# A change to a kernel

A Trainium2 kernel in raw Bass. Each change is traced through the code before it is run; then its result is given, and at the end why.

## The reference

~~~python
import numpy as np
import jax
import jax.numpy as jnp
def _softmax(x, axis=-1):
    return jax.nn.softmax(x, axis=axis)
def _gelu(x):
    return jax.nn.gelu(x, approximate=True)
def _silu(x):
    return jax.nn.silu(x)
def _sigmoid(x):
    return jax.nn.sigmoid(x)
def _layernorm(x, axis=-1, eps=1e-05):
    m = jnp.mean(x, axis=axis, keepdims=True)
    v = jnp.var(x, axis=axis, keepdims=True)
    return (x - m) / jnp.sqrt(v + eps)
def _scatter_add(tgt, idx, src, axis=0):
    return tgt.at[idx].add(src)
def _segment_sum(src, seg, n):
    return jax.ops.segment_sum(src, seg, n)
kernel_name = 'mk_gnn_preln_d2_gnn_r8_fe1c5e'
def setup_inputs(seed: int=0):
    np.random.seed(seed)
    _w = jnp.asarray
    def _rec_inputs():
        import jax
        import jax.numpy as jnp
        _gk = jax.random.key(seed)
        x = -0.0003713 + 1 * jax.random.normal(jax.random.fold_in(_gk, 1), (6250, 128), jnp.float32)
        _s = jax.random.randint(jax.random.fold_in(_gk, 2), (100000,), 0, 6250, jnp.int32)
        _d = jax.random.randint(jax.random.fold_in(_gk, 3), (100000,), 0, 6250, jnp.int32)
        _loop = jnp.arange(6250, dtype=jnp.int32)
        src = jnp.concatenate([_s, _d, _loop])
        dst = jnp.concatenate([_d, _s, _loop])
        _o = jnp.argsort(dst, stable=True)
        src = src[_o]
        dst = dst[_o]
        edge_attr_128 = 9.41057e-06 + 1 * jax.random.normal(jax.random.fold_in(_gk, 13), (206250, 128), jnp.float32)
        return (x, src, dst, edge_attr_128)
    x, src, dst, edge_attr_128 = _rec_inputs()
    def _L0_gnn_setup():
        import jax, jax.numpy as jnp
        import numpy as np
        N_NODES = 12500
        N_EDGES = 200000
        D_IN = 128
        D_OUT = 128
        BN_EPS = 1e-05
        key = jax.random.key(seed)
        ks = jax.random.split(key, 6)
        X = jax.random.normal(ks[0], (N_NODES, D_IN), dtype=jnp.float32)
        W = jax.random.normal(ks[1], (D_OUT, D_IN), dtype=jnp.float32) * (1.0 / np.sqrt(D_IN))
        b = jax.random.normal(ks[2], (D_OUT,), dtype=jnp.float32) * 0.01
        gamma = jnp.ones((D_OUT,), dtype=jnp.float32)
        beta = jnp.zeros((D_OUT,), dtype=jnp.float32)
        src = jax.random.randint(ks[3], (N_EDGES,), 0, N_NODES, dtype=jnp.int64 if jax.config.read('jax_enable_x64') else jnp.int32)
        dst = jax.random.randint(ks[4], (N_EDGES,), 0, N_NODES, dtype=jnp.int64 if jax.config.read('jax_enable_x64') else jnp.int32)
        return {'X': X, 'W': W, 'b': b, 'gamma': gamma, 'beta': beta, 'src': src, 'dst': dst}
    _L0_gnn_all = _L0_gnn_setup()
    _L0_gnn_in = {k: v for k, v in _L0_gnn_all.items() if k in ('W', 'b', 'gamma', 'beta')}
    del _L0_gnn_all
    def _L1_gnn_setup():
        import jax, jax.numpy as jnp
        import numpy as np
        N_NODES = 12500
        N_EDGES = 200000
        N_GRAPHS = 64
        D_X = 128
        D_E = 128
        D_U = 128
        HIDDEN = 128
        OUT = 128
        IN_SIZE = D_X + D_E + D_U
        key = jax.random.key(seed)
        ks = jax.random.split(key, 10)
        x = jax.random.normal(ks[0], (N_NODES, D_X), dtype=jnp.float32)
        edge_index = jax.random.randint(ks[1], (2, N_EDGES), 0, N_NODES, dtype=jnp.int64)
        edge_attr = jax.random.normal(ks[2], (N_EDGES, D_E), dtype=jnp.float32)
        u = jax.random.normal(ks[3], (N_GRAPHS, D_U), dtype=jnp.float32)
        batch = jnp.sort(jax.random.randint(ks[4], (N_NODES,), 0, N_GRAPHS, dtype=jnp.int64))
        W1 = jax.random.normal(ks[5], (IN_SIZE, HIDDEN), dtype=jnp.float32) * (1.0 / np.sqrt(IN_SIZE))
        b1 = jnp.zeros((HIDDEN,), dtype=jnp.float32)
        W2 = jax.random.normal(ks[6], (HIDDEN, HIDDEN), dtype=jnp.float32) * (1.0 / np.sqrt(HIDDEN))
        b2 = jnp.zeros((HIDDEN,), dtype=jnp.float32)
        W3 = jax.random.normal(ks[7], (HIDDEN, OUT), dtype=jnp.float32) * (1.0 / np.sqrt(HIDDEN))
        b3 = jnp.zeros((OUT,), dtype=jnp.float32)
        return {'x': x, 'edge_index': edge_index, 'edge_attr': edge_attr, 'u': u, 'batch': batch, 'W1': W1, 'b1': b1, 'W2': W2, 'b2': b2, 'W3': W3, 'b3': b3}
    _L1_gnn_all = _L1_gnn_setup()
    _L1_gnn_in = {k: v for k, v in _L1_gnn_all.items() if k in ('u', 'W1', 'b1', 'W2', 'b2', 'W3', 'b3')}
    del _L1_gnn_all
    return {'x': x, 'src': src, 'dst': dst, 'edge_attr_128': edge_attr_128, 'L0_gnn_W': _L0_gnn_in['W'], 'L0_gnn_b': _L0_gnn_in['b'], 'L0_gnn_gamma': _L0_gnn_in['gamma'], 'L0_gnn_beta': _L0_gnn_in['beta'], 'L1_gnn_u': _L1_gnn_in['u'], 'L1_gnn_W1': _L1_gnn_in['W1'], 'L1_gnn_b1': _L1_gnn_in['b1'], 'L1_gnn_W2': _L1_gnn_in['W2'], 'L1_gnn_b2': _L1_gnn_in['b2'], 'L1_gnn_W3': _L1_gnn_in['W3'], 'L1_gnn_b3': _L1_gnn_in['b3']}
def reference(x, src, dst, edge_attr_128, L0_gnn_W, L0_gnn_b, L0_gnn_gamma, L0_gnn_beta, L1_gnn_u, L1_gnn_W1, L1_gnn_b1, L1_gnn_W2, L1_gnn_b2, L1_gnn_W3, L1_gnn_b3):
    import jax
    import jax.numpy as jnp
    def _L0_gnn_ref(X, W, b, gamma, beta, src, dst):
        import jax, jax.numpy as jnp
        import numpy as np
        N_NODES = 12500
        N_EDGES = 200000
        D_IN = 128
        D_OUT = 128
        BN_EPS = 1e-05
        H = X @ W.T + b
        mu = jnp.mean(H, axis=0)
        var = jnp.mean(jnp.square(H - mu), axis=0)
        H = (H - mu) * jax.lax.rsqrt(var + BN_EPS) * gamma + beta
        n = X.shape[0]
        ones = jnp.ones(dst.shape, dtype=H.dtype)
        deg_hat = 1.0 + jax.ops.segment_sum(ones, dst, num_segments=n)
        dinv = jax.lax.rsqrt(deg_hat)
        norm = dinv[src] * dinv[dst]
        msg = H[src] * norm[:, None]
        out = jax.ops.segment_sum(msg, dst, num_segments=n)
        out = out + H * (dinv * dinv)[:, None]
        return jax.nn.relu(out)
    def _L1_gnn_ref(x, edge_index, edge_attr, u, batch, W1, b1, W2, b2, W3, b3):
        import jax, jax.numpy as jnp
        import numpy as np
        N_NODES = 12500
        N_EDGES = 200000
        N_GRAPHS = 64
        D_X = 128
        D_E = 128
        D_U = 128
        HIDDEN = 128
        OUT = 128
        IN_SIZE = D_X + D_E + D_U
        edge_dst = edge_index[1]
        agg = jax.ops.segment_sum(edge_attr, edge_dst, num_segments=x.shape[0])
        model_in = jnp.concatenate([x, agg, u[batch]], axis=1)
        h = jax.nn.relu(model_in @ W1 + b1)
        h = jax.nn.relu(h @ W2 + b2)
        return h @ W3 + b3
    edge_index = jnp.stack([src, dst])
    batch0 = jnp.zeros((6250,), jnp.int32)
    h = jnp.maximum(_layernorm(x, axis=-1), 0.0)
    x = x + _L0_gnn_ref(h, L0_gnn_W, L0_gnn_b, L0_gnn_gamma, L0_gnn_beta, src, dst)
    h = jnp.maximum(_layernorm(x, axis=-1), 0.0)
    x = x + _L1_gnn_ref(h, edge_index, edge_attr_128, L1_gnn_u, batch0, L1_gnn_W1, L1_gnn_b1, L1_gnn_W2, L1_gnn_b2, L1_gnn_W3, L1_gnn_b3)
    return x
_drawn_inputs = setup_inputs
def setup_inputs(seed=0):
    import zlib
    import numpy as np
    out = dict(_drawn_inputs(seed))
    spreads = {'L0_gnn_gamma': (1.0, 0.6),
     'L0_gnn_beta': (0.0, 0.1),
     'L1_gnn_b1': (0.0, 0.345),
     'L1_gnn_b2': (0.0, 0.1),
     'L1_gnn_b3': (0.0, 0.1)}
    factors = {'L0_gnn_b': 8.0}
    for name, (base, spread) in spreads.items():
        noise = np.random.default_rng([zlib.crc32(name.encode()), seed]).standard_normal(out[name].shape)
        drawn = base * np.exp(spread * noise) if base else spread * noise
        out[name] = jnp.asarray(drawn.astype(out[name].dtype))
    for name, factor in factors.items():
        out[name] = (out[name] * factor).astype(out[name].dtype)
    return out
~~~

## The kernel

This version passes the check below. Parts that the changes do not touch are left out, as marked.

~~~python
import math
from contextlib import ExitStack
import concourse.bass as bass
from concourse import mybir
F32 = mybir.dt.float32
F32R = mybir.dt.float32r
BF16 = mybir.dt.bfloat16
F16 = mybir.dt.float16
I32 = mybir.dt.int32
I16 = mybir.dt.int16
ALU = mybir.AluOpType
ACT = mybir.ActivationFunctionType
AX = mybir.AxisListType
P = 128
GT = 5
GE = GT * P
CG = 4
CT = CG * GT
W = 32
WT = 6
CP = CT * WT
WC = 96
R = 3
# ... lines 24 to 27 left out
def gnn_kernel(nc, x, src, dst, edge_attr, w_gcn, b_gcn, gamma, beta, u, w1, b1, w2, b2, w3, b3, out):
    N, D = x.shape
    E = src.shape[0]
# ... lines 31 to 33 left out
    CHUNKS = -(-NB // BC)
    FB = N // P
    TAILN = N - FB * P
    S = -(-E // (R * CT * P))
    STEPS = S + 1
    GLESS = (0, 1, 15)
    GN = STEPS - len(GLESS)
    GB = S * CG
    CC = R * S
    FULL = E // GE
    AW = N + WC
    KEYS = NB * WT
    DN = 2 * STEPS
# ... lines 47 to 57 left out
    with ExitStack() as ctx:
        def sb(name, shape, dt=F32, scope=ctx):
            return scope.enter_context(nc.sbuf_tensor(name, shape, dt))
        def bank(name, shape, scope):
            return scope.enter_context(nc.psum_tensor(name, shape, F32))
        def sem(name, scope):
            return scope.enter_context(nc.semaphore(name))
        def chained(v, steps):
            count = [0]
            def link(ins):
                count[0] += 1
                ins.then_inc(steps, 1)
                v.wait_ge(steps, count[0])
            return link
        dinv = sb("dinv", [P, NB])
        acc = sb("acc", [P, 2, AW])
        rel = sb("rel", [P, R, GT, GB], I16)
        drel = sb("drel", [P, DN * CG, GT], I16)
# ... lines 76 to 81 stand in the diff
        slot_now = sb("slot_now", [P, R, S])
        dense_now = sb("dense_now", [CP, DN])
        chunk_start = sb("chunk_start", [1, STEPS, R])
# ... lines 85 to 87 left out
        iota_c = sb("iota_c", [P, WC])
        iota_w = sb("iota_w", [P, W])
# ... lines 90 to 95 left out
        def layer_norm_stats(v, link, stats, mean, var, rstd, shift, var_ready, root_ready, norm_ready, meanwhile=None):
# ... lines 97 to 103 left out
            v.scalar_tensor_tensor(out=var[:], in0=rstd[:], scalar=1.0 / P, in1=shift[:],
                                   op0=ALU.mult, op1=ALU.add).then_inc(var_ready, 1)
# ... lines 106 to 109 left out
            v.scalar_tensor_tensor(out=shift[:], in0=mean[:], scalar=-1.0, in1=rstd[:],
                                   op0=ALU.mult, op1=ALU.mult).then_inc(norm_ready, 1)
# ... lines 112 to 114 left out
        def flat(tile):
            return tile[:].rearrange("p g t -> p (g t)")
        def find_scale(v, link):
            v.scalar_tensor_tensor(out=size[:, 0:1], in0=GAMMA, scalar=-1.0, in1=GAMMA, op0=ALU.mult, op1=ALU.max)
            link(v.scalar_tensor_tensor(out=size[:, 1:2], in0=BETA, scalar=-1.0, in1=BETA, op0=ALU.mult, op1=ALU.max))
            link(v.scalar_tensor_tensor(out=size[:, 0:1], in0=size[:, 0:1], scalar=math.sqrt(N) * 1.01,
                                        in1=size[:, 1:2], op0=ALU.mult, op1=ALU.add))
            link(v.tensor_scalar(size[:, 0:1], size[:, 0:1], 1e-25, None, ALU.max))
            link(v.tensor_single_scalar(size[:, 0:1].bitcast(I32), size[:, 0:1].bitcast(I32), 0x7f800000, ALU.bitwise_and))
            link(v.tensor_scalar(size[:, 1:2], size[:, 0:1], 2.0 ** -14, None, ALU.mult))
            link(v.reciprocal(size[:, 2:3], size[:, 1:2]))
# ... lines 126 to 131 stand in the diff
        HOTS = 4
        drel_last = sb("drel_last", [P, GB, GT], I16, degree)
        iota_deg = sb("iota_deg", [P, WT, CT], I16, degree)
        iota_node = sb("iota_node", [CP, P, S], F16, degree)
        ones_col = sb("ones_col", [P, 1], BF16, degree)
        deg_node = sb("deg_node", [CP, CC], scope=degree)
        node_int = sb("node_int", [CP, 2, CC], I32, degree)
        node_low = sb("node_low", [CP, CC], F16, degree)
        node_block = sb("node_block", [CP, CC], F16, degree)
        tally = sb("tally", [CP, CC], F16, degree)
# ... lines 142 to 144 left out
        hot_ready, counted, low_made, placed_deg, deg_step = (
            sem(f"deg_{n}", degree) for n in "hot counted low_made placed step".split())
        BATCHES = CC // DB
        def make_hot(v, b):
# ... lines 149 to 154 left out
            v.tensor_tensor(hot[b % HOTS][:], offsets.unsqueeze(2).to_broadcast(whole),
                            iota_deg[:].unsqueeze(1).to_broadcast(whole), ALU.is_equal).then_inc(hot_ready, 1)
# ... lines 157 to 170 left out
        def weigh_blocks(v, r):
            whole = [CP, NB, S]
            v.tensor_tensor(block_hot[:, r], block_hot[:, r], tally[:, r * S:(r + 1) * S].unsqueeze(1)
                            .to_broadcast(whole), ALU.mult).then_inc(low_made, 1)
# ... lines 175 to 193 left out
        with ExitStack() as scope:
            raw_d, raw_s = (sb(n, [GB, R, GE], I32, scope) for n in ("raw_d", "raw_s"))
            edge_f, grow, drow = (sb(n, [GB, R, GE], scope=scope) for n in ("edge_f", "grow", "drow"))
# ... lines 197 to 207 left out
            tile_min = sb("tile_min", [GB, R, GT], scope=scope)
# ... lines 209 to 232 left out
            ps_x = bank("ps_x", [P, 512], scope)
            ps_y = bank("ps_y", [P, 512], scope)
            (eps_ok, counting, dst_in, src_in, w_in, zeroed, ident_ok, consts, pen_ok, split, lows_ok, tiles_ok, groups_ok, turned,
             turn_read, lims, chosen, by_ok, rows_t, chunks_ok, slots_t, dve_step, pool_step, var_ok, root_ok, norm_ok,
             w_turned, wg_ready, h_ready, h_turned, ht_ready, lin_ready, lin_saved, bn_ok, minus_ok) = (sem(n, scope) for n in
# ... lines 238 to 246 left out
            TURNS = 4 * R + 1
# ... lines 248 to 250 left out
            x_in = [sem(f"x_in{k}", scope) for k in range(X_PARTS + 1)]
            with nc.Block() as block:
                @block.sync
                def _(sp):
# ... lines 255 to 264 left out
                    sp.dma_start(xs[:, 0:XB, :], x_full[:, 0:XB, :]).then_inc(x_in[0], 16)
                    sp.dma_start(w_raw[:], w_gcn).then_inc(w_in, 16)
                    for k, vec in enumerate((b_gcn, gamma, beta, b1, b2)):
                        sp.dma_start(cols[:, k:k + 1], vec.rearrange("(p a) -> p a", a=1)).then_inc(w_in, 16)
                    sp.dma_start(U, u[0:1, :].rearrange("a p -> p a")).then_inc(w_in, 16)
                    sp.wait_ge(zeroed, 1)
                    sp.dma_start(xs[0:TAILN, FB, :], x[FB * P:N, :]).then_inc(x_in[X_PARTS], 16)
# ... lines 272 to 275 left out
                    sp.wait_ge(dst_in, 16 * ROW_LOADS)
                    sp.wait_ge(src_in, 16 * ROW_LOADS)
                    for k in range(X_PARTS + 1):
                        sp.wait_ge(x_in[k], 16)
                    sp.wait_ge(w_in, 16 * W_LOADS)
                @block.gpsimd
                def _(pool):
# ... lines 283 to 291 left out
                    for first, fill in ((last, NOWHERE), (last + OVER, 0.0), (last + GE, NOWHERE)):
                        ins = pool.affine_select(out=pen[:], in_=pen[:], compare_op=ALU.is_ge, fill=fill,
                                                 base=first - 1, pattern=[[-1, GE]], channel_multiplier=-GE)
# ... lines 295 to 301 stand in the diff
                                  allow_small_or_imprecise_dtypes=True).then_inc(consts, 1)
                    pool.memset(ones_row[:], 1.0).then_inc(consts, 1)
                    pool.memset(ones_col[:], 1.0).then_inc(consts, 1)
                    pool.wait_ge(chosen, 1)
                    pool.wait_ge(lims, 1)
                    for r in range(R):
                        whole = [GB, CG, W]
                        pool.tensor_tensor(by_slot[:, r], in_chunk[:].unsqueeze(2).to_broadcast(whole),
                                           lim[:, r:r + 1].unsqueeze(2).to_broadcast(whole), ALU.mult)
# ... lines 311 to 334 left out
                def _(v):
# ... lines 336 to 351 left out
                    v.tensor_reduce(tile_min[:], edge_f[:].rearrange("g r (t e) -> g r t e", t=GT), AX.X, ALU.min)
                    link(v.tensor_reduce(tile_max[:], raw_d[:].rearrange("g r (t e) -> g r t e", t=GT), AX.X, ALU.max))
                    v.tensor_reduce(lim[:, 0:R], tile_min[:], AX.X, ALU.min)
                    v.tensor_reduce(lim[:, R:2 * R], tile_max[:], AX.X, ALU.max)
                    v.tensor_reduce(minus_lim[:], tile_min[:], AX.X, ALU.min, negate=True).then_inc(minus_ok, 1)
                    link(v.tensor_tensor(tile_span[:], tile_max[:], tile_min[:], ALU.subtract))
                    v.tensor_tensor(group_span[:], lim[:, R:2 * R], lim[:, 0:R], ALU.subtract)
                    link(v.tensor_reduce(widest[:, 0:1], tile_span[:], AX.XY, ALU.max))
                    link(v.tensor_reduce(widest[:, 1:2], group_span[:], AX.X, ALU.max))
                    link(v.tensor_scalar(widest[:, 1:2], widest[:, 1:2], float(WT), None, ALU.mult))
# ... lines 362 to 372 stand in the diff
                        v.wait_ge(x_in[k], 16)
                        for b in range(k * XB, (k + 1) * XB):
# ... lines 375 to 379 left out
                    def first_hots():
                        v.wait_ge(turn_read, R)
# ... lines 382 to 390 left out
                    v.tensor_copy(chunk_start[:, 0:S, 0], by_step[:, :, 0]).then_inc(chunks_ok, 1)
                    v.tensor_reduce(span_row[:, 0:1], high_rows[:, R * GB:(R + 1) * GB], AX.X, ALU.max).then_inc(chunks_ok, 1)
                    def normalize(c):
                        if c >= HELD_H:
                            v.wait_ge(h_turned, c - HELD_H + 1)
                        for k in range(width(c)):
                            n = c * BC + k
                            ins = v.tensor_scalar(h_ring[:, c % HELD_H, k, :], xs[:, n, :], rstd[:, n:n + 1],
                                                  shift[:, n:n + 1], ALU.mult, ALU.add)
# ... lines 400 to 406 left out
                        ins = v.tensor_single_scalar(lo_row[:, k, :].bitcast(I32), raw_s[:, r, :], P - 1, ALU.bitwise_and)
                    ins.then_inc(split, 1)
# ... lines 409 to 424 stand in the diff
                    normalize(2)
                    normalize(3)
                    v.tensor_copy(chunk_start[:, 0:S, 2], by_step[:, :, 2])
                    v.tensor_copy(chunk_start[:, S, 0:1], by_step[:, GN, 1:2])
                    v.tensor_copy(chunk_start[:, S, 2:3], by_step[:, GN + 1, 1:2])
                    for k, first in enumerate(GLESS):
                        last = (GLESS + (STEPS,))[k + 1]
                        if last > first + 1:
                            v.tensor_copy(chunk_start[:, first + 1:last, 1], by_step[:, first - k:last - k - 1, 1])
# ... lines 434 to 468 left out
                    weigh_degrees(v, link, ps_y)
                    for c in range(CHUNKS - 6, CHUNKS):
# ... lines 471 to 476 stand in the diff
                def _(act):
                    def save_turn(k):
# ... lines 479 to 481 left out
                        if R <= k < 2 * R:
                            act.copy(rel[:, k - R], rows[:, 0:GT, 0:GB]).then_inc(turn_read, 1)
# ... lines 484 to 498 left out
                        ins.then_inc(turn_read, 1)
# ... lines 500 to 528 left out
                def _(pe):
                    def turn_rows(k):
                        if 2 <= k < 2 * R:
                            pe.wait_ge(turn_read, k - 1)
                        elif k > 2 * R:
                            pe.wait_ge(turn_read, k)
# ... lines 535 to 555 left out
                    for k in range(R):
                        pe.wait_ge(tiles_ok, k + 1)
# ... lines 558 to 582 left out
                    def turn_h(c):
# ... lines 584 to 586 left out
                        else:
                            pe.wait_ge(turn_read, 2 * R)
# ... lines 589 to 617 left out
        passes = nc.snap(span // (W * WT) + 1)
        chunk_passes = nc.snap(chunk_span // WC + 1)
        with ExitStack() as scope:
            ps_tally = bank("ps_tally", [P, 512], scope)
            ps_degree = bank("ps_degree", [P, 512], scope)
            with nc.If(passes > 1):
                with nc.Fori(1, passes):
                    with nc.Block() as block:
                        @block.vector
                        def _(v):
                            for s in (hot_ready, counted, low_made, placed_deg, deg_step):
                                v.sem_clear(s)
                            v.tensor_scalar(iota_deg[:], iota_deg[:], float(WT), None, ALU.add)
                            v.tensor_scalar(deg_node[:], deg_node[:], float(WT), None, ALU.add)
                    with nc.Block() as block:
                        @block.vector
                        def _(v):
                            link = chained(v, deg_step)
                            low_nodes(v, link)
                            for b in range(BATCHES):
                                make_hot(v, b)
                            for r in range(R):
                                make_low(v, r)
                                ins = make_blocks(v, r)
                            link(ins)
                            weigh_degrees(v, link, ps_tally)
                            v.wait_ge(placed_deg, R)
                            v.tensor_tensor(dinv[:], dinv[:], ps_degree[:, 0:NB], ALU.add)
                        @block.tensor
                        def _(pe):
                            for b in range(BATCHES):
                                count(pe, b, ps_tally)
# ... lines 650 to 655 stand in the diff
            scaled = sb("scaled", [P, ROWS, NC], scope=scope)
            ps_rows = [bank(f"ps_rows{k}", [P, BC, P], scope) for k in range(ROWS)]
            ps_self = [bank(f"ps_self{k}", [P, NC], scope) for k in range(2)]
            (deg_root, dinv_ok, bn_link, affine, scaled_ok, h_back, row_ready, high_ready, low_ready, self_turned,
# ... lines 660 to 666 stand in the diff
                    pool.wait_ge(affine, 1)
                    for c in range(CHUNKS):
                        n = width(c) * P
                        if c >= ROWS:
                            pool.wait_ge(h_back, c - ROWS + 1)
                        pool.tensor_scalar(scaled[:, c % ROWS, 0:n], h_t[:, c * NC:c * NC + n], bn[:, 4:5], bn[:, 6:7],
                                           ALU.mult, ALU.add).then_inc(scaled_ok, 1)
                    pool.memset(acc[:, 0, NB * P:], 0.0)
                @block.tensor
                def _(pe):
                    def turn_self(c):
                        pe.wait_ge(row_ready, c + 1)
                        if c >= 2:
                            pe.wait_ge(self_saved, c - 1)
                        for k in range(width(c)):
                            ins = pe.transpose(ps_self[c % 2][:, k * P:(k + 1) * P], row_ring[:, c % ROWS, k, :], ident[:])
                        ins.then_inc(self_turned, 1)
                    for c in range(CHUNKS):
                        pe.wait_ge(scaled_ok, c + 1)
                        if c >= ROWS:
                            pe.wait_ge(row_ready, c - ROWS + 1)
                        for k in range(width(c)):
                            ins = pe.transpose(ps_rows[c % ROWS][:, k, :], scaled[:, c % ROWS, k * P:(k + 1) * P], ident[:])
                        ins.then_inc(h_back, 1)
                        if c >= 2:
                            turn_self(c - 2)
                    turn_self(CHUNKS - 2)
                    turn_self(CHUNKS - 1)
                @block.scalar
                def _(act):
                    act.activation(dinv[:], dinv[:], ACT.Sqrt, bias=1.0).then_inc(deg_root, 1)
                    def save_self(c):
                        n = width(c) * P
                        act.wait_ge(self_turned, c + 1)
                        act.copy(h_t[:, c * NC:c * NC + n], ps_self[c % 2][:, 0:n]).then_inc(self_saved, 1)
                    for c in range(CHUNKS):
                        n = width(c)
                        act.wait_ge(row_ready, c + 1)
                        act.copy(table_sb[:, c * BC:c * BC + n, 0, :], row_ring[:, c % ROWS, 0:n, :])\
                           .then_inc(high_ready, 1)
                        if c >= 1:
                            save_self(c - 1)
                    save_self(CHUNKS - 1)
                @block.vector
                def _(v):
                    link = chained(v, bn_link)
                    v.memset(h_t[:, N:], 0.0)
                    link(v.reciprocal(bn[:, 3:4], bn[:, 2:3]))
                    link(v.tensor_tensor(bn[:, 4:5], bn[:, 3:4], GAMMA, ALU.mult))
                    link(v.tensor_tensor(bn[:, 5:6], bn[:, 0:1], bn[:, 4:5], ALU.mult))
                    v.tensor_tensor(bn[:, 6:7], BETA, bn[:, 5:6], ALU.subtract).then_inc(affine, 1)
                    v.wait_ge(deg_root, 1)
                    v.reciprocal(dinv[:], dinv[:]).then_inc(dinv_ok, 1)
                    v.wait_ge(dinv_ok, 1)
                    def low_part(c):
                        n = width(c)
                        v.wait_ge(high_ready, c + 1)
                        v.tensor_tensor(table_sb[:, c * BC:c * BC + n, 1, :], row_ring[:, c % ROWS, 0:n, :],
                                        table_sb[:, c * BC:c * BC + n, 0, :], ALU.subtract)\
                         .then_inc(low_ready, 1)
                    for c in range(CHUNKS):
                        n = width(c)
                        if c >= ROWS:
                            v.wait_ge(low_ready, c - ROWS + 1)
                            v.wait_ge(self_turned, c - ROWS + 1)
                        v.wait_ge(h_back, c + 1)
                        v.tensor_tensor(row_ring[:, c % ROWS, 0:n, :], ps_rows[c % ROWS][:, 0:n, :],
                                        dinv[:, c * BC:c * BC + n].unsqueeze(2).to_broadcast([P, n, P]), ALU.mult)\
                         .then_inc(row_ready, 1)
                        if c >= 1:
                            low_part(c - 1)
                    low_part(CHUNKS - 1)
                @block.sync
                def _(sp):
                    for c in range(CHUNKS):
                        n = width(c)
                        sp.wait_ge(low_ready, c + 1)
# ... lines 744 to 750 stand in the diff
        PAIRS = CT // 2
        LAG = 2
        SLOTS = 2 * CP
        TILES = 2 * CT
# ... lines 755 to 786 left out
        with ExitStack() as scope:
            counts_sb = [sb(f"counts_sb{k}", [P, NB, SLOTS], F16, scope) for k in range(2)]
            lo_hot = sb("lo_hot", [P, 2, 2, P, 2], BF16, scope)
            key_hot = sb("key_hot", [P, 2, 2, KEYS, 2], BF16, scope)
# ... lines 791 to 802 left out
            (pass_step, hots, built, saved, multiplied, product_saved, product_turned, product_ready, attr_hots, summed, sums_saved, place_hots,
             placed, added) = (sem(n, scope) for n in (
                "pass_step", "hots", "built", "saved", "multiplied", "product_saved", "product_turned", "product_ready", "attr_hots", "summed",
                "sums_saved", "place_hots", "placed", "added"))
            rows_used, rows_hots = sem("rows_used", scope), sem("rows_hots", scope)
            attr_in = [sem(f"attr_in{k}", scope) for k in range(2)]
# ... lines 809 to 842 stand in the diff
                            pool.dma_reset()
                            for s in (attr_hots, rows_hots, sums_saved, rows_saved, place_hots, placed, added, *gather_in):
                                pool.sem_clear(s)
                        @block.vector
# ... lines 847 to 856 stand in the diff
                            for a in range(CC):
                                r, c = chunk_of(*ATTR[a])
                                if a >= 2:
                                    sp.wait_ge(summed, a - 1)
                                first = (r * GB + c * CG) * GE
                                groups = min(CG, FULL - r * GB - c * CG)
                                held = a % 2 * CG
                                for g in range(groups, CG):
                                    sp.dma_start(attr[:, held + g, :], attr_last).then_inc(last_in, 16)
                                if groups < CG:
                                    sp.wait_ge(last_in, 16 * (CG - groups))
                                sp.dma_start(attr[:, held:held + groups, :],
                                             edge_attr[first:first + groups * GE, :]
# ... lines 870 to 875 stand in the diff
                                    if n >= GATHERS:
                                        pool.wait_ge(rows_used, n - GATHERS + 1)
                                    for g in range(CG):
                                        pool.indirect_dma_start(
                                            gathered[:, n % GATHERS, g, :], None, table,
                                            bass.IndirectOffsetOnAxis(ap=index[:, s * CG + g, t:t + 1], axis=0),
                                        ).then_inc(gather_in[n % GATHERS], 16)
                        @block.scalar
                        def _(act):
                            def save_pair(s, k):
                                n = s * 2 * PAIRS + k
                                act.wait_ge(built, 2 * n + 2)
                                if k == 0 and s >= 2:
                                    act.wait_ge(multiplied, s - 1)
                                act.copy(counts_sb[s % 2][:, :, 2 * k * WT:(2 * k + 2) * WT]
                                         .rearrange("p h (t n) -> p t h n", n=WT),
                                         ps_counts[n % 2][:, :, 0:KEYS].rearrange("p t (h n) -> p t h n", n=WT))\
                                   .then_inc(saved, 1)
                            def save_product(s):
                                act.wait_ge(multiplied, s + 1)
                                if s >= 1:
                                    act.wait_ge(product_turned, s)
                                act.copy(product_t[:], ps_product[s % 2][:, 0:SLOTS]).then_inc(product_saved, 1)
                            def save_sums(a):
                                act.wait_ge(summed, a + 1)
                                if a >= 1:
                                    act.wait_ge(placed, attr_place(a - 1) + 1)
                                act.copy(sums_sb[:, 1, :], ps_sums[:, 1, 0:P]).then_inc(sums_saved, 1)
                            def save_rows(s):
                                k = gathered_before(s)
                                act.wait_ge(rows_used, GT * (k + 1))
                                if k >= 1:
                                    before = max(t for t in range(s) if gathers(t))
                                    act.wait_ge(placed, PLACE_NO["rows", before] + 1)
                                act.copy(sums_sb[:, 0, :], ps_sums[:, 0, 0:P]).then_inc(rows_saved, 1)
# ... lines 911 to 928 left out
                        def _(v):
# ... lines 930 to 932 left out
                            def make_quad(n):
                                if n >= 2:
                                    v.wait_ge(built, QUAD * (n - 1))
# ... lines 936 to 944 left out
                                v.tensor_tensor(key_hot[:, n % 2],
# ... lines 946 to 948 left out
                                 .then_inc(hots, 1)
# ... lines 950 to 955 left out
                            def make_attr_hot(s, j):
                                if s + j >= 1:
                                    v.wait_ge(summed, ATTR_NO[s - 1 + j, 1 - j] + 1)
                                make_hot(attr_hot, *chunk_of(s, j)).then_inc(attr_hots, 1)
                            def make_rows_hot(s):
                                k = gathered_before(s)
                                if k >= 1:
                                    before = max(t for t in range(s) if gathers(t))
                                    v.wait_ge(summed, ATTR_NO[before, 2] + 1)
                                    v.wait_ge(rows_used, GT * k)
                                make_hot(half_hot, 1, k)
                                make_hot(rows_hot, 1, k).then_inc(rows_hots, 1)
                            def make_place(n, nodes):
                                if n >= 2:
                                    v.wait_ge(placed, n - 1)
                                rows = nodes.shape[0]
                                v.tensor_scalar(place_hot[0:rows, n % 2, :], iota_c[0:rows, :], nodes, None,
                                                ALU.is_equal).then_inc(place_hots, 1)
                            def take_product(s):
                                v.wait_ge(product_turned, s + 1)
                                if s >= 1:
                                    v.wait_ge(placed, PLACE_NO["dense1", s - 1] + 1)
                                v.tensor_copy(product[:], ps_product[s % 2][0:CP, 0:2 * P].rearrange("p (j f) -> p j f", j=2))\
                                 .then_inc(product_ready, 1)
# ... lines 980 to 985 left out
                            def add(what, s, r, first, last):
                                n = PLACE_NO[what, s]
                                v.wait_ge(placed, n + 1)
                                if n >= 1:
                                    v.wait_ge(added, n)
# ... lines 991 to 994 left out
                                v.tensor_tensor(win, win, new, ALU.add).then_inc(added, 1)
# ... lines 996 to 1041 left out
                        def _(pe):
                            def build(s, q, first):
                                pair = q // 2
                                if q % 2 == 0 and not (first and pair < 2):
                                    pe.wait_ge(saved, s * (2 * PAIRS) + pair - 1)
                                if q % QUAD == 0:
                                    pe.wait_ge(hots, s * (2 * QUADS) + q // QUAD + 1)
                                b, part, c = q // QUAD % 2, q % QUAD // 2, q % 2
                                pe.matmul(ps_counts[pair % 2][:, c, 0:KEYS], lo_hot[:, b, part, :, c],
                                          key_hot[:, b, part, :, c], start=True, stop=True).then_inc(built, 1)
                            def multiply(side, parts):
# ... lines 1053 to 1057 left out
                                if parts[-1] == 2 * NB - 1:
                                    ins.then_inc(multiplied, 1)
# ... lines 1060 to 1189 left out
        with ExitStack() as scope:
# ... lines 1191 to 1218 left out
            with nc.Block() as block:
                @block.sync
                def _(sp):
                    sp.dma_start(w1_sb[:], w1.rearrange("(k p) n -> p k n", p=P)).then_inc(w_in, 16)
                    sp.dma_start(w2_sb[:], w2).then_inc(w_in, 16)
                    sp.dma_start(w3_sb[:], w3).then_inc(w_in, 16)
                    for c in range(CHUNKS - 1):
                        sp.dma_start(xs[:, c * BC:(c + 1) * BC, :], x_full[:, c * BC:(c + 1) * BC, :])\
                          .then_inc(x_in[c], 16)
                    sp.wait_ge(zeroed, 1)
                    sp.dma_start(xs[0:TAILN, FB, :], x[FB * P:N, :]).then_inc(x_in[CHUNKS - 1], 16)
                    sp.dma_start(b3_rows[:], b3.rearrange("(a n) -> a n", a=1).to_broadcast([P, P]))\
                      .then_inc(b3_in, 16)
                    for c in range(CHUNKS):
                        sp.wait_ge(y_ready, c + 1)
                        rows_of = y_ring[:, c % 2, :].rearrange("p (b f) -> p b f", b=BC)
                        if c < CHUNKS - 1:
                            sp.dma_start(out_full[:, c * BC:(c + 1) * BC, :], rows_of).then_inc(y_out[c % 2], 16)
                        else:
                            sp.dma_start(out[FB * P:N, :], rows_of[0:TAILN, 0, :]).then_inc(y_out[c % 2], 16)
                    for k in range(2):
                        sp.wait_ge(y_out[k], 16 * ((CHUNKS - k + 1) // 2))
                @block.gpsimd
                def _(pool):
                    pool.memset(xs[:, FB, :], 0.0).then_inc(zeroed, 1)
                    pool.wait_ge(b3_in, 16)
                    pool.wait_ge(x1_ready, CHUNKS)
                    for c in range(CHUNKS):
                        n = width(c)
                        if c >= 2:
                            pool.wait_ge(y_ready, c - 1)
                        pool.tensor_tensor(slot(x3_ring, c).rearrange("p (b f) -> p b f", b=n),
                                           xs[:, c * BC:c * BC + n, :],
                                           b3_rows[:].unsqueeze(1).to_broadcast([P, n, P]), ALU.add)\
                            .then_inc(x3_ready, 1)
                @block.vector
                def _(v):
# ... lines 1256 to 1298 left out
                def _(act):
# ... lines 1300 to 1335 left out
                def _(pe):
# ... lines 1337 to 1409 left out
~~~

## The check

Each version is built for the chip and then run in the instruction-level simulator with its race detector on. The run must end, and the outputs must be finite and agree with the reference within bounds. A version can fail by a data race, a semaphore race, a deadlock, NaN or inf, wrong values, a read of memory that it has not written, or a refusal by the build. The simulator fills memory that was never written with NaN and refuses most reads of bytes that still belong to an earlier tile. The race detector takes semaphore waits and drains, with what follows from them, as order. Queue order serves between TensorE's matmuls and transposes, except in the row-tile case below; on another engine it does not order a compute instruction's write after an earlier compute instruction's read, whatever the distance. It also counts as data races, when nothing orders them, two engines on one PSUM bank and 32-partition quadrant, reads included; two matmuls from different row tiles of one tiling mode into one bank and quadrant; and two Pool instructions in which different Q7 cores both read or both write the same 16 partitions, the cores being counted from each operand's start partition. A wait on an engine's compute instruction covers its earlier compute instructions. Most reads of SBUF or PSUM bytes last written under another tensor's name are refused, padding included.

## Change 1, to the kernel above

~~~diff
--- before.py
+++ after.py
@@ -76,6 +76,7 @@
         src_lo = sb("src_lo", [P, DN * CT], F16)
         src_hi = sb("src_hi", [P, DN * CT], F16)
         key = sb("key", [P, DN * CT], F16)
+        within = sb("within", [P, DN * CT], F16)
         index = sb("index", [P, GB, GT], I32)
         slot_node = sb("slot_node", [P, R, S])
         dense_node = sb("dense_node", [CP, DN])
@@ -126,6 +127,17 @@
             v.tensor_tensor(GAMMA, GAMMA, size[:, 2:3], ALU.mult)
             v.tensor_tensor(BETA, BETA, size[:, 2:3], ALU.mult)
             v.tensor_scalar(unscale[:], ident[:], size[:, 1:2], None, ALU.mult)
+        def find_keys(v, link):
+            link(v.tensor_scalar(within[:], flat(drel), 0.0, None, ALU.is_ge))
+            v.tensor_tensor(key[:], flat(drel), src_hi[:], ALU.add)
+            link(v.scalar_tensor_tensor(out=within[:], in0=flat(drel), scalar=float(WT), in1=within[:],
+                                        op0=ALU.is_lt, op1=ALU.mult))
+            v.tensor_tensor(key[:], key[:], within[:], ALU.mult)
+        def begin_pass(v, link):
+            v.tensor_copy(slot_now[:], slot_node[:])
+            v.tensor_copy(dense_now[:], dense_node[:])
+            link(v.tensor_copy(starts[:], chunk_start[:]))
+            v.tensor_scalar(starts_int[:], starts[:], float(N), None, ALU.min)
         h_t = acc[:, 0, 0:NB * P]
         xs = acc[:, 1, 0:NB * P].rearrange("p (b f) -> p b f", f=P)
         degree = ExitStack()
@@ -295,7 +307,7 @@
                         link(ins)
                     pool.sem_inc(pen_ok, 1)
                     for target, pattern, base in (
-                            (iota_c, [[1, WC]], 0), (iota_w, [[1, W]], -W), (iota_deg, [[1, WT], [0, CT]], WT),
+                            (iota_c, [[1, WC]], 0), (iota_w, [[1, W]], 0), (iota_deg, [[1, WT], [0, CT]], 0),
                             (slot_row, [[0, CG], [1, W]], 0), (deg_row, [[1, WT], [0, CT]], 0),
                             (dense_row, [[0, CT], [1, WT]], 0)):
                         pool.iota(target[:], pattern, base=base, channel_multiplier=0,
@@ -362,11 +374,10 @@
                     v.scalar_tensor_tensor(out=lim[:, 6:7], in0=widest[:, 0:1], scalar=float(W), in1=widest[:, 1:2],
                                            op0=ALU.mult, op1=ALU.max).then_inc(lims, 1)
                     for k, r in enumerate(BLOCKS):
-                        v.scalar_tensor_tensor(out=drow[:, k, :].rearrange("g (t e) -> g t e", t=GT),
-                                               in0=edge_f[:, r, :].rearrange("g (t e) -> g t e", t=GT),
-                                               scalar=float(WT),
-                                               in1=tile_min[:, r, :].unsqueeze(2).to_broadcast([GB, GT, P]),
-                                               op0=ALU.add, op1=ALU.subtract).then_inc(tiles_ok, 1)
+                        v.tensor_tensor(drow[:, k, :].rearrange("g (t e) -> g t e", t=GT),
+                                        edge_f[:, r, :].rearrange("g (t e) -> g t e", t=GT),
+                                        tile_min[:, r, :].unsqueeze(2).to_broadcast([GB, GT, P]), ALU.subtract)\
+                         .then_inc(tiles_ok, 1)
                     v.wait_ge(x_in[X_PARTS], 16)
                     v.bn_stats(stats[:, FB, :], xs[:, FB, :])
                     for k in range(X_PARTS):
@@ -409,16 +420,13 @@
                     v.wait_ge(slots_t, 1)
                     v.tensor_copy(deg_node[:], ps_x[0:CP, 2 * CC:3 * CC])
                     link(v.tensor_copy(start_all[:], ps_x[:, CC:2 * CC].rearrange("p (r s) -> p r s", r=R)))
-                    v.scalar_tensor_tensor(out=slot_node[:], in0=ps_x[:, 0:CC].rearrange("p (r s) -> p r s", r=R),
-                                           scalar=-float(W), in1=start_all[:], op0=ALU.add, op1=ALU.subtract)
+                    v.tensor_tensor(slot_node[:], ps_x[:, 0:CC].rearrange("p (r s) -> p r s", r=R), start_all[:],
+                                    ALU.subtract)
                     for k, r in enumerate((0, 2)):
-                        v.scalar_tensor_tensor(out=dense_node[:, k * S:(k + 1) * S],
-                                               in0=ps_x[0:CP, 3 * CC + k * S:3 * CC + (k + 1) * S],
-                                               scalar=-float(WT), in1=start_all[0:CP, r, :],
-                                               op0=ALU.add, op1=ALU.subtract)
-                    v.scalar_tensor_tensor(out=dense_node[:, 2 * S:DN], in0=ps_x[0:CP, 3 * CC + 2 * S:3 * CC + DN],
-                                           scalar=-float(WT), in1=start_all[0:CP, 1, GN:S],
-                                           op0=ALU.add, op1=ALU.subtract)
+                        v.tensor_tensor(dense_node[:, k * S:(k + 1) * S], ps_x[0:CP, 3 * CC + k * S:3 * CC + (k + 1) * S],
+                                        start_all[0:CP, r, :], ALU.subtract)
+                    v.tensor_tensor(dense_node[:, 2 * S:DN], ps_x[0:CP, 3 * CC + 2 * S:3 * CC + DN],
+                                    start_all[0:CP, 1, GN:S], ALU.subtract)
                     low_nodes(v, link)
                     make_hot(v, 2)
                     make_hot(v, 3)
@@ -471,6 +479,9 @@
                         ins = bn_part(c)
                     link(ins)
                     v.bn_aggr(bn[:, 0:2], bstats[:].rearrange("p c k -> p (c k)")).then_inc(bn_ok, 1)
+                    v.wait_ge(turn_read, TURNS)
+                    find_keys(v, link)
+                    begin_pass(v, link)
                     v.wait_ge(placed_deg, R)
                     v.tensor_tensor(dinv[:], dinv[:], ps_x[:, 0:NB], ALU.add)
                 @block.scalar
@@ -650,6 +661,7 @@
                             place_degrees(pe, ps_degree)
         degree.close()
         table_sb = sb("table_sb", [P, NB, 2, P], F16)
+        table_out = sem("table_out", ctx)
         ROWS = 3
         with ExitStack() as scope:
             row_ring = sb("row_ring", [P, ROWS, BC, P], scope=scope)
@@ -660,7 +672,6 @@
              self_saved) = (sem(n, scope) for n in (
                 "deg_root", "dinv_ok", "bn_link", "affine", "scaled_ok", "h_back", "row_ready", "high_ready", "low_ready",
                 "self_turned", "self_saved"))
-            table_out = sem("table_out", scope)
             with nc.Block() as block:
                 @block.gpsimd
                 def _(pool):
@@ -744,7 +755,6 @@
                         sp.dma_start(table_blocks[:, c * BC:c * BC + n, :],
                                      table_sb[:, c * BC:c * BC + n, :, :].rearrange("p b a f -> p b (a f)"))\
                           .then_inc(table_out, 16)
-                    sp.wait_ge(table_out, 16 * CHUNKS)
         ATTRS = 8
         GATHERS = GT
         QUADS = CT // QUAD
@@ -809,34 +819,20 @@
             gather_in = [sem(f"gather_in{k}", scope) for k in range(GATHERS)]
             rows_saved = sem("rows_saved", scope)
             last_in = sem("last_in", scope)
-            with nc.Fori(0, passes):
-                with nc.Block() as block:
-                    @block.vector
-                    def _(v):
-                        v.sem_clear(pass_step)
-                        link = chained(v, pass_step)
-                        inside = key_hot[:].rearrange("p a b n c -> p (a b n c)")[:, 0:DN * CT]
-                        v.tensor_scalar(iota_w[:], iota_w[:], float(W), None, ALU.add)
-                        v.tensor_scalar(slot_node[:], slot_node[:], float(W), None, ALU.add)
-                        v.tensor_scalar(dense_node[:], dense_node[:], float(WT), None, ALU.add)
-                        link(v.tensor_scalar(flat(drel), flat(drel), -float(WT), None, ALU.add))
-                        v.tensor_scalar(slot_now[:], slot_node[:], float(WC), None, ALU.add)
-                        v.tensor_scalar(dense_now[:], dense_node[:], float(WC), None, ALU.add)
-                        v.tensor_scalar(starts[:], chunk_start[:], -float(WC), None, ALU.add)
-                        link(v.tensor_scalar(inside, flat(drel), 0.0, None, ALU.is_ge))
-                        v.tensor_tensor(key[:], flat(drel), src_hi[:], ALU.add)
-                        link(v.scalar_tensor_tensor(out=inside, in0=flat(drel), scalar=float(WT), in1=inside,
-                                                    op0=ALU.is_lt, op1=ALU.mult))
-                        v.tensor_tensor(key[:], key[:], inside, ALU.mult)
-                with nc.Fori(0, chunk_passes):
+            with nc.Fori(0, passes) as slot_pass:
+                with nc.If(slot_pass > 0):
                     with nc.Block() as block:
                         @block.sync
                         def _(sp):
                             for s in (summed, rows_used, last_in, *attr_in):
                                 sp.sem_clear(s)
+                        @block.tensor
+                        def _(pe):
+                            for s in (hots, built, saved):
+                                pe.sem_clear(s)
                         @block.scalar
                         def _(act):
-                            for s in (hots, built, saved, multiplied, product_saved, product_turned, product_ready):
+                            for s in (multiplied, product_saved, product_turned, product_ready):
                                 act.sem_clear(s)
                         @block.gpsimd
                         def _(pool):
@@ -847,10 +843,40 @@
                         def _(v):
                             v.sem_clear(pass_step)
                             link = chained(v, pass_step)
-                            v.tensor_scalar(slot_now[:], slot_now[:], -float(WC), None, ALU.add)
-                            v.tensor_scalar(dense_now[:], dense_now[:], -float(WC), None, ALU.add)
-                            link(v.tensor_scalar(starts[:], starts[:], float(WC), None, ALU.add))
-                            v.tensor_scalar(starts_int[:], starts[:], float(N), None, ALU.min)
+                            v.tensor_scalar(iota_w[:], iota_w[:], float(W), None, ALU.add)
+                            v.tensor_scalar(slot_node[:], slot_node[:], float(W), None, ALU.add)
+                            v.tensor_scalar(dense_node[:], dense_node[:], float(WT), None, ALU.add)
+                            link(v.tensor_scalar(flat(drel), flat(drel), -float(WT), None, ALU.add))
+                            find_keys(v, link)
+                            begin_pass(v, link)
+                with nc.Fori(0, chunk_passes) as chunk_pass:
+                    with nc.If(chunk_pass > 0):
+                        with nc.Block() as block:
+                            @block.sync
+                            def _(sp):
+                                for s in (summed, rows_used, last_in, *attr_in):
+                                    sp.sem_clear(s)
+                            @block.tensor
+                            def _(pe):
+                                for s in (hots, built, saved):
+                                    pe.sem_clear(s)
+                            @block.scalar
+                            def _(act):
+                                for s in (multiplied, product_saved, product_turned, product_ready):
+                                    act.sem_clear(s)
+                            @block.gpsimd
+                            def _(pool):
+                                pool.dma_reset()
+                                for s in (attr_hots, rows_hots, sums_saved, rows_saved, place_hots, placed, added, *gather_in):
+                                    pool.sem_clear(s)
+                            @block.vector
+                            def _(v):
+                                v.sem_clear(pass_step)
+                                link = chained(v, pass_step)
+                                v.tensor_scalar(slot_now[:], slot_now[:], -float(WC), None, ALU.add)
+                                v.tensor_scalar(dense_now[:], dense_now[:], -float(WC), None, ALU.add)
+                                link(v.tensor_scalar(starts[:], starts[:], float(WC), None, ALU.add))
+                                v.tensor_scalar(starts_int[:], starts[:], float(N), None, ALU.min)
                     with nc.Block() as block:
                         @block.sync
                         def _(sp):
@@ -870,6 +896,7 @@
                                              .rearrange("(g p t) f -> p g (t f)", p=P, t=GT)).then_inc(attr_in[a % 2], 16)
                         @block.gpsimd
                         def _(pool):
+                            pool.wait_ge(table_out, 16 * CHUNKS)
                             for s in range(GN):
                                 for t in range(GT):
                                     n = s * GT + t
~~~

### Trace

1. The diff, hunk by hunk:
- New `within`, [P, 1120] F16.
- Helpers `find_keys` (`drel`, `src_hi`, `within`, `key`) and `begin_pass` (`slot_now`, `dense_now`, `starts`, `starts_int`).
- `iota_w` base -W to 0, `iota_deg` base WT to 0.
- `drow` loses its +WT.
- `slot_node` and `dense_node` lose -W and -WT.
- The first block waits `turn_read >= TURNS`, then runs both helpers.
- `table_out` moves to `ctx`; SP's final wait goes.
- The pass prologue becomes conditional on `slot_pass > 0` and `chunk_pass > 0`; clears of `hots`, `built`, `saved` move from ScalarE to TensorE.
- Pool waits for `table_out` before gathers.

2. Constants. S = ceil(206250/7680) = 27, STEPS = 28, GN = 25, CC = 81, GB = 108, DN = 56, DN*CT = 1120. `drel` is [P, 224, 5], flat 1120, so `within`, `key` and `src_hi` match. `dense_node[:, 54:56]` has two columns and `start_all[0:CP, 1, 25:27]` has two. Shapes agree.

3. Do the offsets still agree in pass 0? Formerly `drel` began at d - tile_min + 6 and the prologue took 6 off; now it begins at d - tile_min. `iota_w` formerly went -32 to 0; now it begins at 0. `slot_node` and `dense_node` likewise gained back what they had lost. `slot_now` formerly got +96 and then -96; now it is a copy. `starts` formerly got -96 and then +96; now it is a copy. Pass 1 adds W, adds WT and subtracts WT exactly once. Chunk pass 1 moves by WC once. The same values result.

4. The degree count compares offsets from the turned `drow` rows with `iota_deg`. Both lost 6, and the extra degree loop still adds 6 to `iota_deg` and `deg_node` from pass 1. `deg_node` comes from `ps_x[0:CP, 2 * CC:3 * CC]`, which the diff leaves alone. A padding edge at NOWHERE shifts by 6 with `drel` and `iota_deg` alike before any comparison, so the equality outcomes stand.

5. Operand legality. The new `tensor_tensor` for `slot_node` and for `dense_node` takes one input from PSUM (`ps_x`) and one from SBUF (`start_all`), which the Trainium skill's PSUM page allows: at most one PSUM tensor input for VectorE. `link(...)` on the `start_all` copy precedes the reads. The key operands are SBUF tensors starting at partition 0; int16 and F16 are converted.

6. Are there same-engine races inside `find_keys`? The first write of `within` is linked. The `key` sum follows without a link; the next instruction rewrites `within` in place and is linked. A wait on that instruction covers the earlier `key` write. The product then reads both safely. `begin_pass` reads `slot_node` and `dense_node`, whose writes lie before many links. `starts` is linked before `starts_int` reads it. The final unlinked writes end at the block boundary, where the old prologue's writes also ended. `dinv` is a different buffer. No same-engine pair remains open.

7. Who writes `drel` and `src_hi` before VectorE now reads them in the first block? ScalarE's `save_turn` ends each turn with `then_inc(turn_read, 1)`, and TURNS = 4 * 3 + 1 = 13. Waiting for 13 covers all turns. Some bodies are left out, but the visible `pe.wait_ge(turn_read, k)` fits one increment per turn. Can this wait deadlock? It stands after `bn_aggr`, and the turns feed from rows that VectorE, ScalarE and Pool prepared much earlier. The h transposes already depend on `turn_read`. No printed line makes a turn need VectorE work after `bn_ok`.

8. `chunk_start` is now read in full in the first block. Column 1 copies fill 2:15 and 16:28; entries 0, 1 and 15 need a writer in the left-out lines. The old `starts` instruction also read the full tensor, so a writer exists; its order against this earlier read is not printed. VectorE's own copies lie before several links. This is a residual doubt. The declarations of `starts` and `starts_int` are left out too.

9. The first pass has no clears. Do the semaphores begin at zero? `row_ready`, `h_back` and others are created in a scope after another scope's release, and are waited on from 1 with no clear. Since the kernel above passes with those, the semaphores that the pass loops' scope gets likely start clear too, though that kernel cleared them before their first use. `passes` loops are different: on `slot_pass` 1 the outer conditional clears everything, and on `chunk_pass` 1 the inner one does. With `slot_pass` 1 and `chunk_pass` 0 the outer clears suffice, followed by a block boundary. The lists together still name `hots`, `built`, `saved`, the four product semaphores, `summed`, `rows_used`, the Pool group and `pass_step`.

10. `pass_step` after the outer conditional is 1 + 2 + 1 = 4 rather than 1, and 0 in the first pass. Inside the inner conditional it is cleared before its single link. A use in the main block would be in left-out lines; the printed ones show none.

11. The table DMA can outlive its block. Its source `table_sb` is in `ctx`, so its bytes are not reused when `row_ring` is released, and later printed uses only read it. Its DRAM destination is read by `indirect_dma_start` on Pool, after `pool.wait_ge(table_out, 16 * CHUNKS)`. The increments total exactly 16 * CHUNKS, so the wait needs every DMA to be complete; the DMA page of the Trainium skill says only the full count means landed. The semaphore lives in `ctx` and is never cleared, so later passes find it satisfied. `pool.dma_reset()` now runs only after a main block that includes that wait.

12. `index`, SP's `edge_attr` loads and ScalarE's copies do not touch the DRAM table, so no second reader needs SP's removed wait.

13. Space grows by 2240 bytes per partition for `within`, live throughout. The total cannot be formed from the printed declarations, and no limit is shown to be near.

14. Loop values in `nc.If(slot_pass > 0)` resemble the existing `nc.If(passes > 1)`. All engines take the same branch, and blocks inside it are closed as elsewhere.

15. Weighing: the riskiest new access is the first-block read of `drel` and `src_hi`, closed by `v.wait_ge(turn_read, TURNS)`; the early gather of the table is closed by Pool's new wait. What remains are unprinted lines around `chunk_start` and the unknown space total. The forecast is a pass.

Verdict before the run: it passes the check (chance of passing: 80 in 100).

### Result

The version passed the check. It also gave the right result on a Trainium2 chip.

## Why change 1 passed

A near version gave wrong values:

~~~text
output 0 (6250, 128): relative error 7.635e-01 (under 2e-2 is asked for); farthest at (4338, 13): -0.45931267738342285 for 8.592734336853027
~~~

From that version to this one:

~~~diff
--- before.py
+++ after.py
@@ -823,4 +823,21 @@
                 with nc.If(slot_pass > 0):
                     with nc.Block() as block:
+                        @block.sync
+                        def _(sp):
+                            for s in (summed, rows_used, last_in, *attr_in):
+                                sp.sem_clear(s)
+                        @block.tensor
+                        def _(pe):
+                            for s in (hots, built, saved):
+                                pe.sem_clear(s)
+                        @block.scalar
+                        def _(act):
+                            for s in (multiplied, product_saved, product_turned, product_ready):
+                                act.sem_clear(s)
+                        @block.gpsimd
+                        def _(pool):
+                            pool.dma_reset()
+                            for s in (attr_hots, rows_hots, sums_saved, rows_saved, place_hots, placed, added, *gather_in):
+                                pool.sem_clear(s)
                         @block.vector
                         def _(v):
@@ -832,9 +849,7 @@
                             link(v.tensor_scalar(flat(drel), flat(drel), -float(WT), None, ALU.add))
                             find_keys(v, link)
-                            v.tensor_scalar(slot_now[:], slot_node[:], float(WC), None, ALU.add)
-                            v.tensor_scalar(dense_now[:], dense_node[:], float(WC), None, ALU.add)
-                            v.tensor_scalar(starts[:], chunk_start[:], -float(WC), None, ALU.add)
+                            begin_pass(v, link)
                 with nc.Fori(0, chunk_passes) as chunk_pass:
-                    with nc.If(slot_pass + chunk_pass + 1 > 0):
+                    with nc.If(chunk_pass > 0):
                         with nc.Block() as block:
                             @block.sync
@@ -842,7 +857,11 @@
                                 for s in (summed, rows_used, last_in, *attr_in):
                                     sp.sem_clear(s)
+                            @block.tensor
+                            def _(pe):
+                                for s in (hots, built, saved):
+                                    pe.sem_clear(s)
                             @block.scalar
                             def _(act):
-                                for s in (hots, built, saved, multiplied, product_saved, product_turned, product_ready):
+                                for s in (multiplied, product_saved, product_turned, product_ready):
                                     act.sem_clear(s)
                             @block.gpsimd
~~~

The easiest place to break is the window position of the first pass. `begin_pass` now sets `slot_now`, `dense_now` and `starts` to their true values, with no 96 held in reserve. The move by WC = 96 must therefore be skipped at chunk pass 0, and `with nc.If(chunk_pass > 0):` skips it.

The near version shows what that line prevents. Its condition `slot_pass + chunk_pass + 1 > 0` holds for every pair of non-negative counters, so the move also ran at slot pass 0, chunk pass 0. There the first block had already called `begin_pass`, so `starts` became `chunk_start` + 96 and the node offsets lost 96. Later slot passes began 96 back and came out right. Slot pass 0 therefore visited windows one step too far, and offsets 0 to 95 of each chunk were never placed. Whole sums are then likely missing from many rows, which fits finite values with a relative error of 7.635e-01.

The passing version also replaces the later passes' 96-back start with `begin_pass`, so both entries to the chunk loop use one convention. It clears the semaphores in both conditionals. The rule comes from the code's arithmetic. The message gives only the error, not the line.

The trace in hindsight. Step 3 decided it: it followed `slot_now` and `starts` through the removed +96/-96 pair and had chunk pass 1 move by WC once. Step 9 checked the semaphore clears under the two conditions. Step 15 named other accesses as riskiest, and the near version's fault lay in the offsets of step 3. Steps 7, 8, 10 and 13 rested in part on left-out lines: the turn bodies, the writers of `chunk_start` entries 0, 1 and 15, uses of `pass_step`, and the space total. The pass settles these for the check, and the chip gave the right result. Whether the run entered a second slot or chunk pass is not printed.

To carry over. When a loop prologue that advances state is made conditional, compute each moved value at entry to the first, second and re-entered inner trip, and check that the condition and the initial values follow one convention.
